# A change to a kernel

A Trainium2 kernel in raw Bass. Each change is traced through the code before it is run; then its result is given, and at the end why.

## The inputs

From the reference program:

~~~python
kernel_name = 'mk_xattn_ffn_d1_seqx_r2_7a18c0'
~~~

The reference program's inputs, by name, type and shape:

~~~text
x: float32 [16, 512, 512]
ctx_1024: float32 [16, 77, 512]
mask_Bx1xSxS2_ik0: int32 [16, 1, 512, 77]
L0_xattn_w_q: float32 [512, 512]
L0_xattn_b_q: float32 [512]
L0_xattn_w_k: float32 [512, 512]
L0_xattn_b_k: float32 [512]
L0_xattn_w_v: float32 [512, 512]
L0_xattn_b_v: float32 [512]
L0_xattn_w_out: float32 [512, 512]
L0_xattn_b_out: float32 [512]
L0_ffn_ln_gamma: float32 [512]
L0_ffn_ln_beta: float32 [512]
L0_ffn_fc1_q: int32 [512, 2048]
L0_ffn_fc1_scales: float32 [4, 2048]
L0_ffn_fc1_bias: float32 [2048]
L0_ffn_fc2_q: int32 [2048, 512]
L0_ffn_fc2_scales: float32 [16, 512]
L0_ffn_fc2_bias: float32 [512]
~~~

## The kernel

This version passes the check below. Parts that the changes do not touch are left out, as marked.

~~~python
from contextlib import ExitStack
import concourse.bass as bass
from concourse import mybir
F32 = mybir.dt.float32
F32R = mybir.dt.float32r
I32 = mybir.dt.int32
ALU = mybir.AluOpType
ACT = mybir.ActivationFunctionType
AX = mybir.AxisListType
P = 128
HI, LO = 0, 1
PASSES = ((HI, HI), (HI, LO), (LO, HI))
BATCH, SEQ, DM = 16, 512, 512
KEYS = 77
HEADS, DK = 16, 32
FF = 2048
EPS = 1e-5
ZERO_POINT = 128.0
SCALE = float(DK) ** -0.5
MASKED = -1.0e30
TT = SEQ // P
KT = DM // P
HG = P // DK
GK = HG * KEYS
NF = FF // P
CUTS = (0, 103, 206, GK)
CTX = BATCH * KEYS
CHUNK_B = 4
CHUNK = CHUNK_B * KEYS
LAST = BATCH - 1
LOADS = 4
def value_pieces():
    out = []
    for t in range(3):
        for j in range(HG):
            a, b = max(CUTS[t], j * KEYS), min(CUTS[t + 1], (j + 1) * KEYS)
            if a < b:
                out.append((t, a - CUTS[t], a - j * KEYS, b - a, j))
    return out
def wait(eng, sem, value):
    if isinstance(value, int) and value <= 0:
        return
    eng.wait_ge(sem, value)
def by_parity(b, par):
    return b - par if par else b
def one(ap, b):
    return ap[b:b + 1] if isinstance(b, int) else ap[bass.ds(b, 1)]
def keys_and_values(nc, outer, ctxT, wT, b_k, b_v, k_dram, v_dram, w_q, w_o, k_diag, v_diag):
    ROWS = [(r, min(P, CTX - r)) for r in range(0, CTX, P)]
    NR = len(ROWS)
    NC = BATCH // CHUNK_B
    with ExitStack() as ctx:
        def sb(name, shape, dt=F32):
            return ctx.enter_context(nc.sbuf_tensor(name, shape, dt))
        def sem(name):
            return ctx.enter_context(nc.semaphore(name))
# ... lines 57 to 66 left out
        bank = [ctx.enter_context(nc.psum_tensor(f"kv_bank{i}", [P, 512], F32)) for i in range(4)]
# ... lines 68 to 80 left out
        NK = NC * KT
        @block.sync
        def _(sp):
            def load_w(i):
                sp.dma_start(raw[i % 2][:, :, :], wT[i].rearrange("(k p) n -> p k n", p=P)).then_inc(w_in[i], 16)
            def load_ctx(c):
                sp.dma_start(ctx_raw[c % 2][:, :, :],
                             ctxT.rearrange("(k p) n -> p k n", p=P)[:, :, c * CHUNK:(c + 1) * CHUNK]
                             ).then_inc(c_in[c], 16)
            load_w(0)
            load_ctx(0)
            sp.dma_start(bk[:, :], b_k).then_inc(bias_in, 16)
            sp.dma_start(bv[:, :], b_v.partition_broadcast(P)).then_inc(bias_in, 16)
            load_ctx(1)
            load_w(1)
            for c in range(2, NC):
                sp.wait_ge(c_lo, c - 1)
                load_ctx(c)
            for i in range(2, 4):
                sp.wait_ge(w_lo, i - 1)
                load_w(i)
            for n in range(NK):
                c, g = n // KT, n % KT
                sp.wait_ge(k_lo, n + 1)
                for part in (HI, LO):
                    sp.dma_start(
                        k_dram[c * CHUNK_B:(c + 1) * CHUNK_B, :, part, g, :].rearrange("b p k -> p b k").bitcast(F32),
                        k_out[n % 2][:, part, :].rearrange("p (b k) -> p b k", k=KEYS).bitcast(F32),
                    ).then_inc(k_kept[n % 2], 16)
            for r, (row, rows) in enumerate(ROWS):
                sp.wait_ge(v_lo, r + 1)
                sp.dma_start(v_dram[row:row + rows, :].bitcast(F32),
                             v_out[r % 2][0:rows, :, :].rearrange("p t n -> p (t n)").bitcast(F32)
                             ).then_inc(v_kept[r % 2], 16)
            for i in range(2):
                sp.wait_ge(k_kept[i], 32 * (NK // 2))
                sp.wait_ge(v_kept[i], 16 * (NR // 2))
        @block.gpsimd
        def _(pool):
            nc.gpsimd.memset(k_diag[:, :, :, :].bitcast(F32), 0.0)
            nc.gpsimd.memset(v_diag[:, :, :, :, :].bitcast(F32), 0.0)
        @block.scalar
        def _(act):
            def hi_w(i):
                act.wait_ge(w_in[i], 16)
                nc.scalar.activation(split_to[i][:, HI, :, :], raw[i % 2][:, :, :], ACT.Copy,
                                     scale=factor[i]).then_inc(w_hi, 1)
            def hi_ctx(c):
                act.wait_ge(c_in[c], 16)
                nc.scalar.activation(ctx_s[:, HI, :, c * CHUNK:(c + 1) * CHUNK], ctx_raw[c % 2][:, :, :],
                                     ACT.Copy).then_inc(c_hi, 1)
            hi_w(0)
            hi_ctx(0)
            hi_ctx(1)
            hi_w(1)
            for c in range(2, NC):
                hi_ctx(c)
            act.wait_ge(bias_in, 32)
            for n in range(NK):
                c, g = n // KT, n % KT
                act.wait_ge(full, n + 1)
                if n >= 2:
                    act.wait_ge(k_kept[n % 2], 32 * (n // 2))
                nc.scalar.activation(k_out[n % 2][:, HI, :], bank[n % 4][:, 0:CHUNK], ACT.Identity,
                                     bias=bk[:, g:g + 1]).then_inc(k_hi, 1)
                if n in (4, 8):
                    hi_w(1 + n // 4)
            for r, (row, rows) in enumerate(ROWS):
                act.wait_ge(v_sum, r + 1)
                if r >= 2:
                    act.wait_ge(v_kept[r % 2], 16 * (r // 2))
                nc.scalar.activation(v_out[r % 2][0:rows, HI, :], v32[r % 2][0:rows, :], ACT.Copy).then_inc(v_hi, 1)
        @block.vector
        def _(dve):
            def lo_w(i):
                dve.wait_ge(w_hi, i + 1)
                nc.vector.scalar_tensor_tensor(
                    out=split_to[i][:, LO, :, :], in0=raw[i % 2][:, :, :], scalar=factor[i],
                    in1=split_to[i][:, HI, :, :].bitcast(F32), op0=ALU.mult, op1=ALU.subtract).then_inc(w_lo, 1)
            def lo_ctx(c):
                dve.wait_ge(c_hi, c + 1)
                cols = slice(c * CHUNK, (c + 1) * CHUNK)
                nc.vector.tensor_tensor(ctx_s[:, LO, :, cols], ctx_raw[c % 2][:, :, :],
                                        ctx_s[:, HI, :, cols].bitcast(F32), ALU.subtract).then_inc(c_lo, 1)
            lo_w(0)
            lo_ctx(0)
            lo_ctx(1)
            lo_w(1)
            for c in range(2, NC):
                lo_ctx(c)
            for n in range(NK):
                g = n % KT
                dve.wait_ge(k_hi, n + 1)
                nc.vector.scalar_tensor_tensor(
                    out=k_out[n % 2][:, LO, :], in0=bank[n % 4][:, 0:CHUNK], scalar=bk[:, g:g + 1],
                    in1=k_out[n % 2][:, HI, :].bitcast(F32), op0=ALU.add, op1=ALU.subtract).then_inc(k_lo, 1)
                if n in (4, 8):
                    lo_w(1 + n // 4)
            def lo_v(r):
                rows = ROWS[r][1]
                dve.wait_ge(v_hi, r + 1)
                nc.vector.tensor_tensor(v_out[r % 2][0:rows, LO, :], v32[r % 2][0:rows, :],
                                        v_out[r % 2][0:rows, HI, :].bitcast(F32), ALU.subtract).then_inc(v_lo, 1)
            for r, (row, rows) in enumerate(ROWS):
                dve.wait_ge(full, NK + r + 1)
                wait(dve, v_lo, r - 1)
                nc.vector.tensor_tensor(v32[r % 2][0:rows, :], bank[(NK + r) % 4][0:rows, :], bv[0:rows, :],
                                        ALU.add).then_inc(v_sum, 1)
                if r:
                    lo_v(r - 1)
            lo_v(NR - 1)
        @block.tensor
        def _(pe):
            for n in range(NK):
                c, g = n // KT, n % KT
                if n == 0:
                    pe.wait_ge(w_lo, 1)
                if g == 0:
                    pe.wait_ge(c_lo, c + 1)
                if n >= 4:
                    pe.wait_ge(k_lo, n - 3)
                for i, (s, m) in enumerate(PASSES):
                    for k in range(KT):
                        mm = nc.tensor.matmul(bank[n % 4][:, 0:CHUNK], w_k[:, s, k, g * P:(g + 1) * P],
                                              ctx_s[:, m, k, c * CHUNK:(c + 1) * CHUNK],
                                              start=(i == 0 and k == 0), stop=(i == 2 and k == KT - 1))
                mm.then_inc(full, 1)
            pe.wait_ge(w_lo, 2)
            for r, (row, rows) in enumerate(ROWS):
                if r < 4:
                    pe.wait_ge(k_lo, NK - 3 + r)
                else:
                    pe.wait_ge(v_sum, r - 3)
                for i, (s, m) in enumerate(PASSES):
                    for k in range(KT):
                        mm = nc.tensor.matmul(bank[(NK + r) % 4][0:rows, :], ctx_s[:, s, k, row:row + rows],
                                              w_v[:, m, k, :],
                                              start=(i == 0 and k == 0), stop=(i == 2 and k == KT - 1))
                mm.then_inc(full, 1)
def attention_order():
    work = [(f"Q{g}", 0) for g in range(KT)]
    tile = [(f"A{k}", b) for b in range(2) for k in range(KT)]
    for b in range(BATCH):
# ... lines 224 to 226 left out
        tile += [(f"T{g}{t}", b) for g in range(KT) for t in range(3)] + [(f"A{k}", b + 2) for k in range(KT)]
    work += [("O3", LAST - 1), ("V3", LAST)] + [(f"O{t}", LAST) for t in range(TT)]
    orders = {}
    for ring in (work, tile):
        orders.update({x: n for n, x in enumerate(x for x in ring if 0 <= x[1] < BATCH)})
    return orders
ORDER = attention_order()
PER_SEQ = {"Q": 12, "V": 12, "O": 12, "A": 16, "T": 16}
# ... lines 235 to 239 left out
def bank_of(what, b):
    return ORDER[(what, b if isinstance(b, int) else BATCH // 2)] % 2
def attention(nc, x, mask, b_q, b_o, ident_dram, k_dram, v_dram, x2_dram, w_q, w_o, k_diag, v_diag):
    with ExitStack() as ctx:
        def sb(name, shape, dt=F32):
            return ctx.enter_context(nc.sbuf_tensor(name, shape, dt))
        def sem(name):
            return ctx.enter_context(nc.semaphore(name))
# ... lines 248 to 271 left out
        score = ctx.enter_context(nc.psum_tensor("score", [P, TT, 512], F32))
        work = [ctx.enter_context(nc.psum_tensor(f"work{i}", [P, 512], F32)) for i in range(2)]
        tbank = [ctx.enter_context(nc.psum_tensor(f"tbank{i}", [P, 512], F32)) for i in range(2)]
# ... lines 275 to 288 left out
        def run(eng, start, body, end):
            start()
            body(0, 0)
            body(1, 1)
            with eng.Fori(1, BATCH // 2 - 1) as pair:
                body(pair * 2, 0)
                body(pair * 2 + 1, 1)
            body(BATCH - 2, 0)
            body(LAST, 1)
            end()
        def exists(b):
            return not isinstance(b, int) or 0 <= b < BATCH
        @block.sync
        def _(sp):
            def load_x(b):
                if exists(b):
                    if not (isinstance(b, int) and b == 0):
                        sp.wait_ge(t_full, ordinal("A3", b - 1) + 1)
                    sp.dma_start(x_sb[:, :, :], one(x, b).rearrange("o (t p) n -> (o p) t n", p=P)).then_inc(x_in, 16)
# ... lines 308 to 321 left out
            def load_v(b, par):
                if exists(b):
                    if not (isinstance(b, int) and b < 2):
                        sp.wait_ge(work_full, ordinal("V3", b - 2) + 1)
                    seqs = v_dram.rearrange("(b k) (m d) -> b k m d", k=KEYS, d=P)
# ... lines 327 to 342 left out
            def start():
                load_x(0)
                sp.dma_start(ident[:, :], ident_dram).then_inc(const_in, 16)
                sp.dma_start(bq_in[:, :], b_q).then_inc(const_in, 16)
                sp.dma_start(bo[:, :], b_o.partition_broadcast(P)).then_inc(const_in, 16)
                load_mask(0, 0)
                load_k(0, 0)
                load_x(1)
                load_k(1, 1)
                load_mask(1, 1)
                load_v(0, 0)
            def body(b, par):
                load_res(b - 1, 0)
                load_x(b + 2)
                load_res(b - 1, 1)
                load_res(b - 1, 2)
                load_k(b + 2, par)
                store_x2(b - 2, 3)
                load_v(b + 1, 1 - par)
                load_res(b - 1, 3)
                load_mask(b + 2, par)
                for t in range(3):
                    store_x2(b - 1, t)
            def end():
                store_x2(LAST - 1, 3)
                for t in range(TT):
                    load_res(LAST, t)
                for t in range(TT):
                    store_x2(LAST, t)
                for t in range(TT):
                    sp.wait_ge(x2_out[t], 16 * BATCH)
            run(sp, start, body, end)
        @block.gpsimd
        def _(pool):
            def finish_ln(b):
                if exists(b):
                    pool.wait_ge(var_done, b * 2 + 2)
                    wait(pool, xn_done, b * TT)
                    nc.gpsimd.tensor_tensor(rstd[:, :], var_eps[:, :], minus_half[:, :], ALU.pow).then_inc(rstd_done, 1)
                    pool.wait_ge(rstd_done, b + 1)
                    nc.gpsimd.tensor_tensor(shift[:, :], neg_mean[:, :], rstd[:, :], ALU.mult).then_inc(ln_done, 1)
# ... lines 384 to 393 left out
            def start():
                nc.gpsimd.memset(minus_half[:, :], -0.5).then_inc(half_set, 1)
                pool.wait_ge(half_set, 1)
                finish_ln(0)
                finish_ln(1)
                norm(0, 0)
                pool.wait_ge(const_in, 48)
            def body(b, par):
                norm(b, 1)
                add_bo(b - 1, 0)
                norm(b, 2)
                add_bo(b - 1, 1)
                norm(b, 3)
                finish_ln(b + 2)
                add_bo(b - 1, 2)
                norm(b + 1, 0)
                add_bo(b - 1, 3)
            def end():
                for t in range(TT):
                    add_bo(LAST, t)
            run(pool, start, body, end)
        @block.scalar
        def _(act):
            def make_xn(b, tiles):
                if exists(b):
                    act.wait_ge(ln_done, b + 1)
                    for t in tiles:
                        nc.scalar.activation(x_sb[:, t, :], x_sb[:, t, :], ACT.Identity,
                                             scale=rstd[:, t:t + 1], bias=shift[:, t:t + 1]).then_inc(xn_done, 1)
            def x_his(b, k):
                if exists(b):
                    act.wait_ge(t_full, ordinal(f"A{k}", b) + 1)
                    if k == 0 and exists(b - 1):
                        act.wait_ge(work_full, ordinal("Q3", b - 1) + 1)
                    nc.scalar.activation(xT[:, HI, k, :], tbank[bank_of(f"A{k}", b)][:, :],
# ... lines 429 to 445 left out
            def exps(b, g, t):
                if exists(b):
                    if t == 0:
                        act.wait_ge(peaked, b * KT + (g + 1))
                    for j in range(HG):
                        tile = prob[:, g, t, j * KEYS:(j + 1) * KEYS]
                        ins = nc.scalar.activation(tile, tile, ACT.Exp, scale=1.0,
                                                   bias=neg_peak[:, g, t * HG + j:t * HG + j + 1])
                    if t == TT - 1:
                        ins.then_inc(exp_done, 1)
            def a_his(b, par, g):
                if exists(b):
                    act.wait_ge(work_full, ordinal(f"V{g}", b) + 1)
                    if g == 0 and exists(b - 2):
                        act.wait_ge(work_full, ordinal("O3", b - 2) + 1)
                    nc.scalar.activation(aT[:, par, HI, g, :], work[bank_of(f"V{g}", b)][:, :],
                                         ACT.Copy).then_inc(a_hi, 1)
            def start():
                make_xn(0, range(TT))
                for k in range(KT):
                    x_his(0, k)
                act.wait_ge(bq_done, 1)
                for g in range(KT):
                    q_his(0, g)
                make_xn(1, range(TT))
                for t in range(TT):
                    exps(0, 0, t)
                for k in range(KT):
                    x_his(1, k)
                for t in range(TT):
                    exps(0, 1, t)
            def body(b, par):
                for g in range(KT):
                    eb, eg = (b, g + 2) if g < 2 else (b + 1, g - 2)
                    t_his(b, g, 0)
                    t_his(b, g, 1)
                    exps(eb, eg, 0)
                    exps(eb, eg, 1)
                    t_his(b, g, 2)
                    exps(eb, eg, 2)
                    q_his(b + 1, g)
                    if g == 2:
                        make_xn(b + 2, (0, 1))
                    exps(eb, eg, 3)
                    if g == 2:
                        make_xn(b + 2, (2, 3))
                    if g == 3:
                        for k in range(KT):
                            x_his(b + 2, k)
                    if g == 0:
                        a_his(b - 1, 1 - par, 3)
                    else:
                        a_his(b, par, g - 1)
            def end():
                a_his(LAST, 1, 3)
            run(act, start, body, end)
        @block.vector
        def _(dve):
            def token_stats(b, tiles):
                if exists(b):
                    if tiles[0] == 0:
                        dve.wait_ge(x_in, b * 16 + 16)
                        wait(dve, ln_done, b)
                    for t in tiles:
                        nc.vector.bn_stats(stats[:, t, :], x_sb[:, t, :]).then_inc(ln_own, 1)
# ... lines 511 to 540 left out
            def a_los(b, par, g):
                if exists(b):
                    dve.wait_ge(a_hi, b * KT + (g + 1))
                    nc.vector.tensor_tensor(aT[:, par, LO, g, :], work[bank_of(f"V{g}", b)][:, :],
                                            aT[:, par, HI, g, :].bitcast(F32), ALU.subtract).then_inc(work_free, 1)
# ... lines 546 to 557 left out
            def by_head(g):
                return prob[:, g, :, :].rearrange("p t (h k) -> p (t h) k", k=KEYS)
# ... lines 560 to 576 left out
            def start():
                nc.vector.memset(carrier[:, 0:1], 0.0)
                token_stats(0, range(TT))
                layernorm(0)
                dve.wait_ge(const_in, 48)
                nc.vector.tensor_scalar(bq[:, :], bq_in[:, :], SCALE, None, ALU.mult).then_inc(bq_done, 1)
                make_bias(0, 0)
                for k in range(KT):
                    x_los(0, k)
                dve.wait_ge(bq_done, 1)
                q_los(0, 0)
                q_los(0, 1)
                mask_scores(0, 0, 0)
                q_los(0, 2)
                peaks(0, 0)
                mask_scores(0, 0, 1)
                q_los(0, 3)
                token_stats(1, range(TT))
                layernorm(1)
                peaks(0, 1)
                mask_scores(0, 0, 2)
                peaks(0, 2)
                for k in range(KT):
                    x_los(1, k)
                totals(0, 0)
                totals(0, 1)
            def body(b, par):
                for g in range(KT):
                    t_los(b, g, 0)
                    t_los(b, g, 1)
                    if g == 0:
                        mask_scores(b, par, 3)
                    else:
                        mask_scores(b + 1, 1 - par, g - 1)
                    t_los(b, g, 2)
                    if g == 0:
                        peaks(b, 3)
                    else:
                        peaks(b + 1, g - 1)
                    q_los(b + 1, g)
                    if g == 3:
                        x_los(b + 2, 0)
                        x_los(b + 2, 1)
                    if g == 0:
                        project(b - 2, 3)
                        make_bias(b + 1, 1 - par)
                        token_stats(b + 2, (0, 1))
                        totals(b, 2)
                        a_los(b - 1, 1 - par, 3)
                    else:
                        project(b - 1, g - 1)
                        if g == 1:
                            token_stats(b + 2, (2, 3))
                            totals(b, 3)
                            layernorm(b + 2)
                        else:
                            totals(b + 1, g - 2)
                        if g == 3:
                            x_los(b + 2, 2)
                            x_los(b + 2, 3)
                        a_los(b, par, g - 1)
            def end():
                project(LAST - 1, 3)
                a_los(LAST, 1, 3)
                for t in range(TT):
                    project(LAST, t)
            run(dve, start, body, end)
        @block.tensor
        def _(pe):
# ... lines 646 to 660 left out
            def queries(b, g):
                if exists(b):
# ... lines 663 to 665 left out
                    for i, (s, m) in enumerate(PASSES):
                        for k in range(KT):
                            mm = nc.tensor.matmul(to[:, :], w_q[:, s, k, g * P:(g + 1) * P], xT[:, m, k, :],
                                                  start=(i == 0 and k == 0), stop=(i == 2 and k == KT - 1))
                    mm.then_inc(work_full, 1)
            def scores(b, par, g):
# ... lines 672 to 689 left out
            def weigh_values(b, par, g):
                if exists(b):
# ... lines 692 to 695 left out
                    for t in range(3):
                        n = CUTS[t + 1] - CUTS[t]
                        for i, (s, m) in enumerate(PASSES):
                            mm = nc.tensor.matmul(to[:, :], v_diag[0:n, par, t, s * KT + g, :],
                                                  pT[0:n, g % 2, m, t, :],
                                                  start=(t == 0 and i == 0), stop=(t == 2 and i == 2))
                    mm.then_inc(work_full, 1)
            def project(b, par, t):
                if exists(b):
                    to = free_bank(f"O{t}", b)
                    if t == 0:
                        pe.wait_ge(work_free, ordinal("V3", b) + 1)
                    for i, (s, m) in enumerate(PASSES):
                        for g in range(KT):
                            mm = nc.tensor.matmul(to[:, :], aT[:, par, s, g, t * P:(t + 1) * P], w_o[:, m, g, :],
                                                  start=(i == 0 and g == 0), stop=(i == 2 and g == KT - 1))
                    mm.then_inc(work_full, 1)
            def start():
                pe.wait_ge(const_in, 48)
                for k in range(KT):
                    transpose_x(0, k)
                queries(0, 0)
                queries(0, 1)
                scores(0, 0, 0)
                queries(0, 2)
                scores(0, 0, 1)
                queries(0, 3)
                scores(0, 0, 2)
                for k in range(KT):
                    transpose_x(1, k)
            def body(b, par):
                for g in range(KT):
                    transpose_p(b, g, 0)
                    transpose_p(b, g, 1)
                    if g == 0:
                        scores(b, par, 3)
                    else:
                        scores(b + 1, 1 - par, g - 1)
                    transpose_p(b, g, 2)
                    queries(b + 1, g)
                    if g == 0:
                        project(b - 2, par, 3)
                        weigh_values(b - 1, 1 - par, 3)
                    else:
                        if g == 3:
                            transpose_x(b + 2, 0)
                            transpose_x(b + 2, 1)
                        project(b - 1, 1 - par, g - 1)
                        if g == 3:
                            transpose_x(b + 2, 2)
                            transpose_x(b + 2, 3)
                        weigh_values(b, par, g - 1)
            def end():
                project(LAST - 1, 0, 3)
                weigh_values(LAST, 1, 3)
                for t in range(TT):
                    project(LAST, 1, t)
            run(pe, start, body, end)
def feed_forward(nc, x2_dram, out, ident_dram, gamma, beta, q1, s1, b1, q2, s2, b2):
    with ExitStack() as ctx:
        def sb(name, shape, dt=F32):
            return ctx.enter_context(nc.sbuf_tensor(name, shape, dt))
        def sem(name):
            return ctx.enter_context(nc.semaphore(name))
        ident = sb("ident3", [P, P])
        w1_at = nc.sbuf_base
        w1 = sb("w1", [P, KT, FF], F32R)
        w1_codes = nc.alloc_sbuf_tensor_at("w1_codes", [P, KT, FF], I32, offset=w1_at)
        w2_at = nc.sbuf_base
        w2 = sb("w2", [P, 2, NF, DM], F32R)
        w2_codes = nc.alloc_sbuf_tensor_at("w2_codes", [P, 2, NF, DM], I32, offset=w2_at)
        w2_f = nc.alloc_sbuf_tensor_at("w2_f", [P, 2, NF, DM], F32, offset=w2_at)
        hT = [sb(f"hT{i}", [P, 2, KT, SEQ], F32R) for i in range(2)]
        gam, bet = sb("gamma_col", [P, KT]), sb("beta_col", [P, KT])
        s1_col = sb("s1_col", [P, KT, NF])
        b1_col = sb("b1_col", [P, NF])
        b2_half = sb("b2_half", [P, DM])
        x2 = sb("x2", [P, 2, TT, DM])
        h = sb("h", [P, TT, DM])
        h_f = sb("h_f", [P, 2, SEQ])
        stats, mv = sb("stats3", [P, TT, 6]), sb("mv3", [P, TT, 2])
        var_eps, rstds = sb("var_eps3", [P, 2, TT]), sb("rstds", [P, 2, TT])
        neg_mean, minus_half = sb("neg_mean3", [P, TT]), sb("minus_half3", [P, 2, TT])
        carrier = sb("carrier3", [P, 2])
        h_scale, h_shift = rstds[:, 1, :], sb("h_shift", [P, TT])
        u_scale, u_shift = sb("u_scale", [P, TT]), sb("u_shift", [P, TT])
        y = sb("y", [P, 2, SEQ])
        th = sb("th", [P, 2, SEQ])
        a = sb("a", [P, 2, 2, SEQ], F32R)
        acc = ctx.enter_context(nc.psum_tensor("acc", [P, TT, 512], F32))
        g_bank = [ctx.enter_context(nc.psum_tensor(f"g_bank{k}", [P, 512], F32)) for k in range(KT)]
        const_in, b2_done = sem("const_in3"), sem("b2_done")
        w_in = [sem(f"w_in3_{i}") for i in range(LOADS)]
        w1_done, q_f, w_f, w2_hi, w2_lo = (sem(n) for n in ("w1_done", "q_f", "w_f", "w2_hi", "w2_lo"))
        x2_in = [sem(f"x2_in{i}") for i in range(2)]
        out_kept = [sem(f"out_kept{i}") for i in range(2)]
        half_set, own, var_done, rstd_done, ln_done = (
            sem(n) for n in ("half_set3", "ln_own3", "var_done3", "rstd_done3", "ln_done3"))
        h_done, r_done, res_done = sem("h_done"), sem("r_done"), sem("res_done")
        h_full, h_scaled, h_hi, h_lo = sem("h_full"), sem("h_scaled"), sem("h_hi"), sem("h_lo")
        g_full, y_begun, added, th_done, a_done, a_hi, a_lo = (
            sem(n) for n in ("g_full", "y_begun", "added", "th_done", "a_done", "a_hi3", "a_lo3"))
        f2_done, acc_full, out_ready = sem("f2_done"), sem("acc_full"), sem("out_ready")
        block = ctx.enter_context(nc.Block())
        AHEAD = 2
        ADDS = KT - 1
        NEXT_STATS = {2: (0, 1), 3: (2, 3)}
        NEXT_ROWS = {4: (0, 1), 5: (2, 3)}
        NEXT_RES = {6: (0, 1), 7: (2, 3)}
        NEXT_H = {8: 0, 9: 1, 11: 2, 13: 3}
        def run(eng, start, body, end):
            start()
            body(0, 0)
            body(1, 1)
            with eng.Fori(1, BATCH // 2 - 1) as pair:
                body(pair * 2, 0)
                body(pair * 2 + 1, 1)
            body(BATCH - 2, 0)
            body(LAST, 1)
            end()
        def exists(b):
            return not isinstance(b, int) or 0 <= b < BATCH
        def first(b):
            return isinstance(b, int) and b == 0
        def back(b, f, steps):
            return (b, f - steps) if f >= steps else (b - 1, f - steps + NF)
        @block.sync
        def _(sp):
            def load_x2(b, par):
                if exists(b):
                    if exists(b - 2):
                        sp.wait_ge(out_kept[par], by_parity(b, par) * (8 * TT))
                    sp.dma_start(x2[:, par, :, :], one(x2_dram, b).rearrange("o (t p) n -> (o p) t n", p=P)
                                 ).then_inc(x2_in[par], 16)
            def store(b, par):
                if exists(b):
                    for t in range(TT):
                        sp.wait_ge(out_ready, b * TT + (t + 1))
                        sp.dma_start(one(out, b)[:, t * P:(t + 1) * P, :].rearrange("o p n -> (o p) n"),
                                     x2[:, par, t, :]).then_inc(out_kept[par], 16)
            def load_w(f):
                if f >= LOADS:
                    sp.wait_ge(w2_lo, f - LOADS + 1)
                cols = slice(f * P, (f + 1) * P)
                sp.dma_start(w1_codes[:, :, cols], q1.rearrange("(k p) n -> p k n", p=P)[:, :, cols]
                             ).then_inc(w_in[f % LOADS], 16)
                sp.dma_start(w2_codes[:, LO, f, :], q2[cols, :]).then_inc(w_in[f % LOADS], 16)
                sp.dma_start(w2_f[:, HI, f, :], s2[f, :].partition_broadcast(P)).then_inc(w_in[f % LOADS], 16)
            def start():
                load_x2(0, 0)
                load_w(0)
                for to, of in ((ident, ident_dram), (gam, gamma), (bet, beta), (b1_col, b1)):
                    sp.dma_start(to[:, :], of).then_inc(const_in, 16)
                sp.dma_start(s1_col[:, :, :], s1).then_inc(const_in, 16)
                load_w(1)
                sp.dma_start(b2_half[:, :], b2.partition_broadcast(P)).then_inc(const_in, 16)
                load_w(2)
                load_x2(1, 1)
                for f in range(3, NF):
                    load_w(f)
            def body(b, par):
                if not first(b):
                    store(b - 1, 1 - par)
                    load_x2(b + 1, 1 - par)
            def end():
                store(LAST, 1)
                for i in range(2):
                    sp.wait_ge(out_kept[i], 8 * TT * BATCH)
            run(sp, start, body, end)
        @block.gpsimd
        def _(pool):
            def residual(b, par):
                if exists(b):
                    for t in range(TT):
                        pool.wait_ge(r_done, b * TT + (t + 1))
                        nc.gpsimd.tensor_tensor(x2[:, par, t, :], x2[:, par, t, :], b2_half[:, :],
                                                ALU.add).then_inc(res_done, 1)
            def finish_ln(b):
                if exists(b):
                    pool.wait_ge(var_done, b * 3 + 3)
                    wait(pool, r_done, b * TT)
                    nc.gpsimd.tensor_tensor(rstds[:, :, :], var_eps[:, :, :], minus_half[:, :, :],
                                            ALU.pow).then_inc(rstd_done, 1)
                    pool.wait_ge(rstd_done, b + 1)
                    nc.gpsimd.tensor_tensor(h_shift[:, :], neg_mean[:, :], h_scale, ALU.mult).then_inc(ln_done, 1)
                    nc.gpsimd.tensor_tensor(u_shift[:, :], neg_mean[:, :], rstds[:, 0, :], ALU.mult).then_inc(ln_done, 1)
                    nc.gpsimd.tensor_scalar(u_scale[:, :], rstds[:, 0, :], 1.0, None, ALU.add).then_inc(ln_done, 1)
            def dequantise(f):
                cols = slice(f * P, (f + 1) * P)
                pool.wait_ge(w_in[f % LOADS], 48 * (f // LOADS + 1))
                nc.gpsimd.tensor_scalar(w1[:, :, cols], w1_codes[:, :, cols], -ZERO_POINT, None,
                                        ALU.add).then_inc(w1_done, 1)
                w = w2_f[:, LO, f, :]
                nc.gpsimd.tensor_scalar(w, w2_codes[:, LO, f, :], -ZERO_POINT, None, ALU.add).then_inc(q_f, 1)
                pool.wait_ge(q_f, f + 1)
                nc.gpsimd.tensor_tensor(w, w, w2_f[:, HI, f, :], ALU.mult).then_inc(w_f, 1)
            def h_los(b, par):
                if exists(b):
                    for k in range(KT):
                        pool.wait_ge(h_hi, b * KT + (k + 1))
                        nc.gpsimd.tensor_tensor(hT[par][:, LO, k, :], h_f[:, k % 2, :],
                                                hT[par][:, HI, k, :].bitcast(F32), ALU.subtract).then_inc(h_lo, 1)
            def start():
                nc.gpsimd.memset(minus_half[:, :, :], -0.5).then_inc(half_set, 1)
                pool.wait_ge(half_set, 1)
                finish_ln(0)
                dequantise(0)
                h_los(0, 0)
                dequantise(1)
                pool.wait_ge(b2_done, 1)
            def body(b, par):
                if first(b):
                    for f in range(AHEAD, 2 * AHEAD):
                        dequantise(f)
                    residual(0, 0)
                    for f in range(2 * AHEAD, NF):
                        dequantise(f)
                        if f == 8:
                            finish_ln(1)
                else:
                    finish_ln(b + 1)
                residual(b + 1, 1 - par)
                h_los(b + 1, 1 - par)
            run(pool, start, body, lambda: None)
        @block.scalar
        def _(act):
            def make_h(b, par, tiles):
                if exists(b):
                    if tiles[0] == 0:
                        act.wait_ge(ln_done, b * 3 + 3)
                        if exists(b - 1):
                            act.wait_ge(h_full, b * KT)
                    for t in tiles:
                        nc.scalar.activation(h[:, t, :], x2[:, par, t, :], ACT.Identity,
                                             scale=rstds[:, 1, t:t + 1], bias=h_shift[:, t:t + 1]).then_inc(h_done, 1)
            def make_r(b, par, tiles):
                if exists(b):
                    for t in tiles:
                        act.wait_ge(h_done, b * TT + (t + 1))
                        nc.scalar.activation(x2[:, par, t, :], x2[:, par, t, :], ACT.Identity,
                                             scale=u_scale[:, t:t + 1], bias=u_shift[:, t:t + 1]).then_inc(r_done, 1)
            def h_his(b, par, k):
                if exists(b):
                    act.wait_ge(h_full, b * KT + (k + 1))
                    wait(act, h_lo, b * KT + (k - 1))
                    nc.scalar.activation(h_f[:, k % 2, :], g_bank[k][:, :], ACT.Identity,
                                         scale=gam[:, k:k + 1], bias=bet[:, k:k + 1]).then_inc(h_scaled, 1)
                    act.wait_ge(h_scaled, b * KT + (k + 1))
                    if k == 0 and exists(b - 2):
                        act.wait_ge(g_full, (b - 1) * (NF * KT))
                    nc.scalar.activation(hT[par][:, HI, k, :], h_f[:, k % 2, :], ACT.Copy).then_inc(h_hi, 1)
            def split_w(f):
                act.wait_ge(w_f, f + 1)
                nc.scalar.activation(w2[:, HI, f, :], w2_f[:, LO, f, :], ACT.Copy,
                                     scale=0.25).then_inc(w2_hi, 1)
            def begin(b, f):
                n = b * NF + f
                act.wait_ge(g_full, n * KT + 1)
                wait(act, a_lo, n - 1)
                nc.scalar.activation(y[:, f % 2, :], g_bank[0][:, :], ACT.Identity, scale=s1_col[:, 0, f:f + 1],
                                     bias=b1_col[:, f:f + 1]).then_inc(y_begun, 1)
            def tanh(b, f):
                n = b * NF + f
                act.wait_ge(added, (n + 1) * ADDS)
                nc.scalar.activation(th[:, f % 2, :], y[:, f % 2, :], ACT.Tanh, scale=0.5).then_inc(th_done, 1)
            def a_his(b, f):
                if exists(b):
                    n = b * NF + f
                    act.wait_ge(a_done, n + 1)
                    wait(act, f2_done, n - 1)
                    nc.scalar.activation(a[:, f % 2, HI, :], y[:, f % 2, :], ACT.Copy).then_inc(a_hi, 1)
            def start():
                act.wait_ge(const_in, 96)
                make_h(0, 0, range(TT))
                split_w(0)
                for k in range(KT):
                    h_his(0, 0, k)
                split_w(1)
                make_r(0, 0, range(TT))
            def body(b, par):
                for f in range(NF):
                    if f - 1 in NEXT_H:
                        h_his(b + 1, 1 - par, NEXT_H[f - 1])
                    begin(b, f)
                    a_his(*back(b, f, 1))
                    if first(b) and f + AHEAD < NF:
                        split_w(f + AHEAD)
                    if f in NEXT_ROWS:
                        make_h(b + 1, 1 - par, NEXT_ROWS[f])
                    if f in NEXT_RES:
                        make_r(b + 1, 1 - par, NEXT_RES[f])
                    tanh(b, f)
            def end():
                a_his(LAST, NF - 1)
            run(act, start, body, end)
        @block.vector
        def _(dve):
            def token_stats(b, par, tiles):
                if exists(b):
                    if tiles[0] == 0:
                        dve.wait_ge(x2_in[par], by_parity(b, par) * 8 + 16)
                        wait(dve, ln_done, b * 3)
                    for t in tiles:
                        nc.vector.bn_stats(stats[:, t, :], x2[:, par, t, :]).then_inc(own, 1)
            def layernorms(b):
                if exists(b):
                    dve.wait_ge(own, b * 8 + 4)
                    nc.vector.tensor_copy(carrier[:, 1:2], carrier[:, 0:1])
                    for t in range(TT):
                        nc.vector.bn_aggr(mv[:, t, :], stats[:, t, :]).then_inc(own, 1)
                    mean, var = mv[:, :, 0], mv[:, :, 1]
                    dve.wait_ge(own, b * 8 + 8)
                    nc.vector.tensor_scalar(var_eps[:, 0, :], var, EPS, None, ALU.add).then_inc(var_done, 1)
                    nc.vector.tensor_scalar(var_eps[:, 1, :], var, 1.0 + EPS, EPS * EPS,
                                            ALU.mult, ALU.add).then_inc(var_done, 1)
                    nc.vector.tensor_scalar(neg_mean[:, :], mean, -1.0, None, ALU.mult).then_inc(var_done, 1)
            def split_w(f):
                dve.wait_ge(w2_hi, f + 1)
                nc.vector.scalar_tensor_tensor(out=w2[:, LO, f, :], in0=w2_f[:, LO, f, :], scalar=0.25,
                                               in1=w2[:, HI, f, :].bitcast(F32),
                                               op0=ALU.mult, op1=ALU.subtract).then_inc(w2_lo, 1)
            def add_group(b, f, k):
                n = b * NF + f
                dve.wait_ge(g_full, n * KT + (k + 1))
                if k == 1:
                    dve.wait_ge(y_begun, n + 1)
                else:
                    dve.wait_ge(added, n * ADDS + (k - 1))
                nc.vector.scalar_tensor_tensor(out=y[:, f % 2, :], in0=g_bank[k][:, :], scalar=s1_col[:, k, f:f + 1],
                                               in1=y[:, f % 2, :], op0=ALU.mult, op1=ALU.add).then_inc(added, 1)
            def activate(b, f):
                if exists(b):
                    dve.wait_ge(th_done, b * NF + (f + 1))
                    nc.vector.scalar_tensor_tensor(out=y[:, f % 2, :], in0=th[:, f % 2, :], scalar=1.0,
                                                   in1=y[:, f % 2, :], op0=ALU.add, op1=ALU.mult).then_inc(a_done, 1)
            def a_los(b, f):
                if exists(b):
                    dve.wait_ge(a_hi, b * NF + (f + 1))
                    nc.vector.tensor_tensor(a[:, f % 2, LO, :], y[:, f % 2, :], a[:, f % 2, HI, :].bitcast(F32),
                                            ALU.subtract).then_inc(a_lo, 1)
            def outputs(b, par, tiles):
                if exists(b):
                    for t in tiles:
                        if t < TT - 1:
                            dve.wait_ge(acc_full, b * (TT - 1) + (t + 1))
                        else:
                            dve.wait_ge(f2_done, b * NF + NF)
                        dve.wait_ge(res_done, b * TT + (t + 1))
                        nc.vector.tensor_tensor(x2[:, par, t, :], acc[:, t, :], x2[:, par, t, :],
                                                ALU.add).then_inc(out_ready, 1)
            def start():
                nc.vector.memset(carrier[:, 0:1], 0.0)
                dve.wait_ge(const_in, 96)
                token_stats(0, 0, range(TT))
                layernorms(0)
                nc.vector.tensor_scalar(b2_half[:, :], b2_half[:, :], 0.5, None, ALU.mult).then_inc(b2_done, 1)
                split_w(0)
                split_w(1)
            def body(b, par):
                for f in range(NF):
                    activate(*back(b, f, 1))
                    if f == 2:
                        outputs(b - 1, 1 - par, (0, 1))
                    add_group(b, f, 1)
                    a_los(*back(b, f, 1))
                    if f == 2:
                        outputs(b - 1, 1 - par, (2, 3))
                    add_group(b, f, 2)
                    if first(b) and f + AHEAD < NF:
                        split_w(f + AHEAD)
                    add_group(b, f, 3)
                    if f in NEXT_STATS:
                        token_stats(b + 1, 1 - par, NEXT_STATS[f])
                    if f == max(NEXT_STATS):
                        layernorms(b + 1)
            def end():
                activate(LAST, NF - 1)
                a_los(LAST, NF - 1)
                outputs(LAST, 1, range(TT))
            run(dve, start, body, end)
        @block.tensor
        def _(pe):
            def transpose_h(b, k):
                if exists(b):
                    if k == 0:
                        pe.wait_ge(h_done, b * TT + TT)
                    for t in range(TT):
                        mm = nc.tensor.transpose(g_bank[k][:, t * P:(t + 1) * P], h[:, t, k * P:(k + 1) * P],
                                                 ident[:, :])
                    mm.then_inc(h_full, 1)
            def group_used(b, f, k):
                if k == 0:
                    wait(pe, y_begun, b * NF + (f + 1))
                else:
                    wait(pe, added, (b * NF + f) * ADDS + k)
            def fc1(b, par, f):
                if f == 0:
                    pe.wait_ge(h_lo, b * KT + KT)
                if first(b):
                    pe.wait_ge(w1_done, f + 1)
                for k in range(KT):
                    group_used(*back(b, f, 1), k)
                    if f and NEXT_H.get(f - 1) == k and exists(b + 1):
                        pe.wait_ge(h_scaled, (b + 1) * KT + (k + 1))
                    for part in (HI, LO):
                        mm = nc.tensor.matmul(g_bank[k][:, :], w1[:, k, f * P:(f + 1) * P], hT[par][:, part, k, :],
                                              start=(part == HI), stop=(part == LO))
                    mm.then_inc(g_full, 1)
            def fc2(b, f):
                if not exists(b):
                    return
                n = b * NF + f
                pe.wait_ge(a_lo, n + 1)
                if first(b):
                    pe.wait_ge(w2_lo, f + 1)
                for t in range(TT):
                    if f == 0 and exists(b - 1):
                        pe.wait_ge(out_ready, b * TT + (t - 3))
                    for i, (s, m) in enumerate(PASSES):
                        mm = nc.tensor.matmul(acc[:, t, :], a[:, f % 2, s, t * P:(t + 1) * P], w2[:, m, f, :],
                                              start=(f == 0 and i == 0), stop=(f == NF - 1 and i == 2))
                    if f == NF - 1 and t < TT - 1:
                        mm.then_inc(acc_full, 1)
                mm.then_inc(f2_done, 1)
            def start():
                pe.wait_ge(const_in, 96)
                for k in range(KT):
                    transpose_h(0, k)
            def body(b, par):
                for f in range(NF):
                    fc1(b, par, f)
                    fc2(*back(b, f, 2))
                    if f in NEXT_H and exists(b + 1):
                        group_used(b, f, NEXT_H[f])
                        transpose_h(b + 1, NEXT_H[f])
            def end():
                fc2(LAST, NF - 2)
                fc2(LAST, NF - 1)
            run(pe, start, body, end)
def xattn_ffn(nc, x, ctxT, mask, wqT, b_q, wkT, b_k, wvT, b_v, woT, b_o, ident, gamma, beta, q1, s1, b1, q2, s2, b2,
              out):
    k_dram = nc.dram_tensor("k_kept_dram", (BATCH, P, 2, KT, KEYS), F32R, kind="Internal").ap()
    v_dram = nc.dram_tensor("v_kept_dram", (CTX, 2 * DM), F32R, kind="Internal").ap()
    x2_dram = nc.dram_tensor("x2_kept_dram", (BATCH, SEQ, DM), F32, kind="Internal").ap()
    with ExitStack() as ctx:
        w_q = ctx.enter_context(nc.sbuf_tensor("w_q", [P, 2, KT, DM], F32R))
        w_o = ctx.enter_context(nc.sbuf_tensor("w_o", [P, 2, KT, DM], F32R))
        k_diag = ctx.enter_context(nc.sbuf_tensor("k_diag", [P, 2, 2 * KT, GK], F32R))
        v_diag = ctx.enter_context(nc.sbuf_tensor("v_diag", [P, 2, 3, 2 * KT, P], F32R))
        keys_and_values(nc, ctx, ctxT, (wkT, wvT, wqT, woT), b_k, b_v, k_dram, v_dram, w_q, w_o, k_diag, v_diag)
        attention(nc, x, mask, b_q, b_o, ident, k_dram, v_dram, x2_dram, w_q, w_o, k_diag, v_diag)
    feed_forward(nc, x2_dram, out, ident, gamma, beta, q1, s1, b1, q2, s2, b2)
def kernel(x, ctx_1024, mask_Bx1xSxS2_ik0, L0_xattn_w_q, L0_xattn_b_q, L0_xattn_w_k, L0_xattn_b_k, L0_xattn_w_v,
           L0_xattn_b_v, L0_xattn_w_out, L0_xattn_b_out, L0_ffn_ln_gamma, L0_ffn_ln_beta, L0_ffn_fc1_q,
           L0_ffn_fc1_scales, L0_ffn_fc1_bias, L0_ffn_fc2_q, L0_ffn_fc2_scales, L0_ffn_fc2_bias):
    import numpy as np
    import concourse.bacc as bacc
    from concourse.bass_utils import run_bass_kernel_spmd
    def column(v):
        return np.asarray(v).reshape(-1, P).T
    arrays = {
        "x": x,
        "ctxT": np.asarray(ctx_1024).reshape(CTX, DM).T,
        "mask": np.asarray(mask_Bx1xSxS2_ik0).reshape(BATCH, SEQ, KEYS),
        "wqT": np.asarray(L0_xattn_w_q).T,
        "b_q": column(L0_xattn_b_q),
        "wkT": np.asarray(L0_xattn_w_k).T,
        "b_k": column(L0_xattn_b_k),
        "wvT": np.asarray(L0_xattn_w_v).T,
        "b_v": L0_xattn_b_v,
        "woT": np.asarray(L0_xattn_w_out).T,
        "b_o": L0_xattn_b_out,
        "identity": np.eye(P, dtype=np.float32),
        "gamma": column(L0_ffn_ln_gamma),
        "beta": column(L0_ffn_ln_beta),
        "fc1_q": L0_ffn_fc1_q,
        "fc1_scales": np.asarray(L0_ffn_fc1_scales).reshape(KT, NF, P).transpose(2, 0, 1),
        "fc1_bias": column(L0_ffn_fc1_bias),
        "fc2_q": L0_ffn_fc2_q,
        "fc2_scales": L0_ffn_fc2_scales,
        "fc2_bias": L0_ffn_fc2_bias,
    }
    nc = bacc.Bacc("TRN2", target_bir_lowering=False, num_devices=1)
    given, args = {}, []
    for name, a in arrays.items():
        a = np.ascontiguousarray(a)
        given[f"in_{name}"] = a
        args.append(nc.dram_tensor(f"in_{name}", a.shape, mybir.dt.from_np(a.dtype), kind="ExternalInput").ap())
    out = nc.dram_tensor("out_x", (BATCH, SEQ, DM), F32, kind="ExternalOutput").ap()
    xattn_ffn(nc, *args, out)
    return run_bass_kernel_spmd(nc, [given], core_ids=[0]).results[0]["out_x"]
~~~

## The check

Each version is built for the chip and then run in the instruction-level simulator with its race detector on. The run must end, and the outputs must be finite and agree with the reference within bounds. A version can fail by a data race, a semaphore race, a deadlock, NaN or inf, wrong values, a read of memory that it has not written, or a refusal by the build. The simulator fills memory that was never written with NaN and refuses most reads of bytes that still belong to an earlier tile.

## Change 1, to the kernel above

~~~diff
--- before.py
+++ after.py
@@ -799,10 +799,11 @@
         block = ctx.enter_context(nc.Block())
         AHEAD = 2
         ADDS = KT - 1
-        NEXT_STATS = {2: (0, 1), 3: (2, 3)}
-        NEXT_ROWS = {4: (0, 1), 5: (2, 3)}
-        NEXT_RES = {6: (0, 1), 7: (2, 3)}
-        NEXT_H = {8: 0, 9: 1, 11: 2, 13: 3}
+        NEXT_STATS = {4: 0, 5: 1, 6: 2, 7: 3}
+        NEXT_ROWS = {8: (0, 1), 9: (2, 3)}
+        NEXT_H = {10: 0, 11: 1, 12: 2, 13: 3}
+        NEXT_RES = {12: (0, 1), 13: (2, 3)}
+        H_EARLY = (0, 1)
         def run(eng, start, body, end):
             start()
             body(0, 0)
@@ -910,12 +911,12 @@
                     residual(0, 0)
                     for f in range(2 * AHEAD, NF):
                         dequantise(f)
-                        if f == 8:
+                        if f == AHEAD + min(NEXT_ROWS):
                             finish_ln(1)
                 else:
                     finish_ln(b + 1)
+                h_los(b + 1, 1 - par)
                 residual(b + 1, 1 - par)
-                h_los(b + 1, 1 - par)
             run(pool, start, body, lambda: None)
         @block.scalar
         def _(act):
@@ -955,9 +956,9 @@
                 nc.scalar.activation(y[:, f % 2, :], g_bank[0][:, :], ACT.Identity, scale=s1_col[:, 0, f:f + 1],
                                      bias=b1_col[:, f:f + 1]).then_inc(y_begun, 1)
             def tanh(b, f):
-                n = b * NF + f
-                act.wait_ge(added, (n + 1) * ADDS)
-                nc.scalar.activation(th[:, f % 2, :], y[:, f % 2, :], ACT.Tanh, scale=0.5).then_inc(th_done, 1)
+                if exists(b):
+                    act.wait_ge(added, (b * NF + (f + 1)) * ADDS)
+                    nc.scalar.activation(th[:, f % 2, :], y[:, f % 2, :], ACT.Tanh, scale=0.5).then_inc(th_done, 1)
             def a_his(b, f):
                 if exists(b):
                     n = b * NF + f
@@ -974,18 +975,21 @@
                 make_r(0, 0, range(TT))
             def body(b, par):
                 for f in range(NF):
-                    if f - 1 in NEXT_H:
+                    if f - 1 in NEXT_H and NEXT_H[f - 1] not in H_EARLY:
                         h_his(b + 1, 1 - par, NEXT_H[f - 1])
                     begin(b, f)
+                    tanh(*back(b, f, 1))
                     a_his(*back(b, f, 1))
+                    if f in NEXT_H and NEXT_H[f] in H_EARLY:
+                        h_his(b + 1, 1 - par, NEXT_H[f])
                     if first(b) and f + AHEAD < NF:
                         split_w(f + AHEAD)
                     if f in NEXT_ROWS:
                         make_h(b + 1, 1 - par, NEXT_ROWS[f])
                     if f in NEXT_RES:
                         make_r(b + 1, 1 - par, NEXT_RES[f])
-                    tanh(b, f)
             def end():
+                tanh(LAST, NF - 1)
                 a_his(LAST, NF - 1)
             run(act, start, body, end)
         @block.vector
@@ -1053,19 +1057,23 @@
                 split_w(1)
             def body(b, par):
                 for f in range(NF):
+                    if f == 2:
+                        outputs(b - 1, 1 - par, (2,))
+                    add_group(b, f, 1)
+                    if f == 2:
+                        outputs(b - 1, 1 - par, (3,))
                     activate(*back(b, f, 1))
-                    if f == 2:
-                        outputs(b - 1, 1 - par, (0, 1))
-                    add_group(b, f, 1)
+                    add_group(b, f, 2)
+                    if f == 1:
+                        outputs(b - 1, 1 - par, (0,))
                     a_los(*back(b, f, 1))
-                    if f == 2:
-                        outputs(b - 1, 1 - par, (2, 3))
-                    add_group(b, f, 2)
+                    if f == 1:
+                        outputs(b - 1, 1 - par, (1,))
                     if first(b) and f + AHEAD < NF:
                         split_w(f + AHEAD)
                     add_group(b, f, 3)
                     if f in NEXT_STATS:
-                        token_stats(b + 1, 1 - par, NEXT_STATS[f])
+                        token_stats(b + 1, 1 - par, (NEXT_STATS[f],))
                     if f == max(NEXT_STATS):
                         layernorms(b + 1)
             def end():
@@ -1117,6 +1125,10 @@
                     if f == NF - 1 and t < TT - 1:
                         mm.then_inc(acc_full, 1)
                 mm.then_inc(f2_done, 1)
+            def next_h(b, f):
+                if exists(b + 1):
+                    group_used(b, f, NEXT_H[f])
+                    transpose_h(b + 1, NEXT_H[f])
             def start():
                 pe.wait_ge(const_in, 96)
                 for k in range(KT):
@@ -1124,10 +1136,11 @@
             def body(b, par):
                 for f in range(NF):
                     fc1(b, par, f)
+                    if f in NEXT_H and NEXT_H[f] in H_EARLY:
+                        next_h(b, f)
                     fc2(*back(b, f, 2))
-                    if f in NEXT_H and exists(b + 1):
-                        group_used(b, f, NEXT_H[f])
-                        transpose_h(b + 1, NEXT_H[f])
+                    if f in NEXT_H and NEXT_H[f] not in H_EARLY:
+                        next_h(b, f)
             def end():
                 fc2(LAST, NF - 2)
                 fc2(LAST, NF - 1)
~~~

### Trace

1. The hunks, in order, all in `feed_forward`.
- Tables: stats at f=4..7 (one tile each), `make_h` at 8 and 9, `NEXT_H` {10:0, 11:1, 12:2, 13:3}, `make_r` at 12 and 13, new `H_EARLY = (0, 1)`.
- Pool: `finish_ln(1)` moves behind `dequantise(10)` (2 + 8); `h_los` now precedes `residual`.
- `tanh`: gains an `exists` guard, same count on `added`.
- ACT body: `tanh` runs one f late, after `begin`; `h_his` 0 and 1 run in their own f; `end` gains the last `tanh`.
- DVE body: `activate` goes behind `add_group(b, f, 1)`, `a_los` behind `add_group(b, f, 2)`; `outputs` tiles 0 and 1 at f=1, 2 and 3 at f=2; `token_stats` gets a 1-tuple.
- PE: new `next_h`; for k=0,1 it runs before `fc2`, for k=2,3 after it.
No tensor, semaphore or shape is added.

2. Weight preparation in body(0). Can `finish_ln(1)` block Pool for ever? It waits `var_done` 6, which `layernorms(1)` gives at DVE f=7. DVE f=7 first runs `split_w(9)`, needing `w2_hi` 10, so ACT `split_w(9)` at f=7 and `w_f` 10 from `dequantise(9)`. That lies before `dequantise(10)`. `load_w(10)` needs `w2_lo` 7, DVE f=4. PE at f=7 needs `w1_done` 8. ACT f=8 runs `split_w(10)` before `make_h(1)`, needing `w_f` 11, which Pool gives before it enters `finish_ln(1)`. After that Pool runs `dequantise(11)`, wanted by ACT only at f=9. Its wait for `r_done` 4 is met by `make_r(0)` in `start`. No cycle.

3. `token_stats(b+1)`. At f=4 the tile is 0, so `tiles[0] == 0` holds and waits `x2_in` and `ln_done` (b+1)*3; tiles 1..3 follow on the same queue. `own` rises by 4, then `bn_aggr` by 4, matching `b * 8 + 4` and `b * 8 + 8`. The x2 load for b+1 follows `store(b-1)`, which needs `out_ready` through tile 3, given at DVE f=2. That precedes f=4.

4. The moved `tanh`: can ACT, DVE and PE lock? ACT at f: `begin(f)` waits `g_full` for f, group 0, and `a_lo` n-1, i.e. `a_los(f-2)`, at DVE iteration f-1. That iteration's `activate(f-2)` waits on `tanh(f-2)`, and its `a_los(f-2)` on `a_his(f-2)`; both are at ACT iteration f-1. `tanh(f-1)` then waits `added` for all three adds of f-1, DVE iteration f-1. `a_his(f-1)` waits `a_done`: DVE iteration f runs `add_group(f,1)` first, which needs `y_begun` for f, already given by `begin(f)`, then `activate(f-1)`. Its `f2_done` wait is met by `fc2(f-3)`, PE iteration f-1. The chain always runs backwards.

5. The same at the batch seam, b=1, f=0 (n=16). `begin(1,0)` waits `g_full` 65 and `a_lo` 15. PE `fc1(1,0)` waits `h_lo` 8 and, for the banks, `y_begun` 16 and `added` up to 48, all from f=15. `a_lo` 15 is `a_los(0,14)`, DVE f=15. Then `tanh(0,15)` waits `added` 48. DVE's `add_group(1,0,1)` needs only `begin`. For b=0, `back(0,0,1)` is (-1,15), so `exists` skips it. In `end`, `tanh(LAST, 15)` precedes `a_his`, and DVE's `end` consumes both. In the loop, b=pair*2-1 takes part only in linear expressions, as `activate` already uses.

6. Buffers under the shift. Is `th[f%2]` overwritten while `activate(f-2)` reads it? `tanh(f)` comes after `begin(f+1)`, whose `a_lo` wait covers `a_los(f-1)`, later on DVE than `activate(f-2)`; ACT also waited `a_done` of f-2 in `a_his(f-2)`. Is `y[f%2]` rewritten early? `begin(f)` waits for `a_los(f-2)`, which itself follows `a_hi`, `a_done` and `th_done` of f-2, so every reader is finished. `a[f%2]` HI waits `f2_done` n-1, the `fc2` two trips back, and LO follows `a_hi`. The adds of f touch the other half of `y` than `activate(f-1)` and `a_los(f-1)`. The second and third adds each wait on the previous `added`.

7. `outputs` at f=1. DVE waits `acc_full` (b-1)*3+1, issued by `fc2(b-1,15)` on PE at f=1, after `fc1(b,1)`. That `fc1` needs only the reads of f=0. `fc2(b-1,15)` needs `a_lo` for (b-1,15), and `a_los(b-1,15)` is at DVE f=0. So tile 0 arrives, then tile 1. Could the read collide with PE? `acc[:, t, :]` is 512 fp32, one 2 KiB bank per t; while DVE reads bank t=0, PE writes the others. The Trainium skill's PSUM page counts a collision by bank and quadrant, so separate banks are clean. `fc2(b,0)` waits `out_ready` b*TT+t-3 per tile before rewriting, and the four `out_ready` increments still come in tile order. Tile 3 waits `f2_done`, which PE f=1 completes; `res_done` for b-1 was met by Pool's earlier `residual`.

8. Early transposes, f=10. PE: `fc1(b,10)`, then `group_used(b,10,0)` waits `y_begun` of f=10; `transpose_h` waits `h_done` (b+1)*4+4, from `make_h` at ACT f=8 and 9. ACT at f=10 passes `begin`, `tanh(9)` and `a_his(9)` (its `f2_done` is `fc2(7)`, PE f=9), then `h_his(0)` takes `h_full`. Neither needs PE's delayed `fc2(8)`. `fc1(b,11)` waits `h_scaled` for k=0 through `NEXT_H.get(f - 1)` before overwriting `g_bank[0]`.

f=11: PE waits `added` n*3+1, DVE `add_group(11,1)`, which needs ACT `begin(11)`: group 0 of `fc1(11)` and `a_los(9)`, DVE f=10. `a_his(10)` needs `fc2(8)`, PE f=10. Then `h_his(1)`. `fc1(12)` waits for its scaling.

9. Late transposes. f=12: `fc2(10)` needs `a_los(10)`, DVE f=11, whose `a_his(10)` precedes `h_his(1)` on ACT. `next_h` waits `added` n*3+2; `add_group(12,2)` follows `activate(11)`, fed by `tanh(11)` at ACT f=12. ACT then runs `h_his(2)` at the top of f=13, and `fc1(13)` waits on it only at k=2. f=13: all three adds, then `h_his(3)` at ACT f=14, awaited by `fc1(14)` at k=3. The two conditions split k=0..3 without repeat or gap.

10. `h_f`, `hT`, `h` and Pool. For b=0, `h_his(1,·)` waits `h_lo` 3, 4, 5, 6, which frees each `h_f[k%2]`. `h_lo` 5 and 6 come from `h_los(1)`, now ahead of `residual(1)`. This order matters: `make_r` tiles 2 and 3 come after `h_his(2)`, so a leading `residual` would have stopped; with the new order `h_los` waits on `h_hi` alone. Pool reaches it once `dequantise(15)` is done, which needs `w2_lo` 12, DVE f=9. `hT[1-par]` waits `g_full` b*64 at k=0, so `fc1(b-1)` has finished reading. `make_h` waits `h_full` (b+1)*4 before replacing `h`.

11. x2 and the scalars. `make_r` waits `h_done`, so `make_h` has read x2; the stats read precedes `ln_done`. `finish_ln(b+2)` waits `r_done` (b+2)*4, so `rstds`, `u_scale` and `u_shift` are free. `residual` waits `r_done` per tile.

12. Weighing. The riskiest new accesses are the `g_bank[0]` and `g_bank[1]` transposes ahead of `fc2`; `group_used` before and the `h_scaled` wait in `fc1` after close them. The Pool order that could hang was swapped to match `make_r`. The arithmetic and accumulation flags are unchanged, and no fault was found in the hunks. The left-out lines belong to earlier phases and are unchanged. The forecast is a pass.

Verdict before the run: it passes the check (chance of passing: 92 in 100).

### Result

The version passed the check.

## Why change 1 passed

A near version deadlocked:

~~~text
DeadlockException: Deadlock detected!
simulate(): machine quiescent with 11 timeline(s) still parked — deadlock:
  Core 0: ACT waits for PL, PL waits for DVE, DVE waits for ACT.
  The program has branches, so an instruction said to be still to come may never run.
  Core 0: ACT is stuck at I-5684 (Activation, kernel.py:950): w_f (Sem171) is 9 and must be >= 10. PL I-5394 (TensorTensor, kernel.py:892) would add 1, but comes 7 instructions after I-5384, where PL is stuck; 6 more instructions would add to it.
[cut]
~~~

From that version to this one:

~~~diff
--- before.py
+++ after.py
@@ -912,5 +912,5 @@
                     for f in range(2 * AHEAD, NF):
                         dequantise(f)
-                        if f == 8:
+                        if f == AHEAD + min(NEXT_ROWS):
                             finish_ln(1)
                 else:
~~~

The change could most easily have broken in body(0), where Pool's `finish_ln(1)` sits among the `dequantise` calls. `finish_ln(1)` waits `var_done` 6, which `layernorms(1)` gives at DVE f=7, because `max(NEXT_STATS)` is now 7. Before that, DVE runs `split_w(f + AHEAD)` up to `split_w(9)`, which waits for ACT's `split_w(9)` and so for `w_f` 10 from `dequantise(9)`.

`if f == AHEAD + min(NEXT_ROWS):` gives 2 + 8 = 10, so `dequantise(9)` and `dequantise(10)` are both issued before Pool stops. ACT's f=8 `split_w(10)` also precedes `make_h(1)`.

The near version kept `if f == 8:`. Pool then stopped after `dequantise(8)`, with `w_f` at 9. The message shows this: ACT stuck with `w_f (Sem171) is 9 and must be >= 10`, the increment coming from a Pool TensorTensor 7 instructions after the stuck one, and the cycle ACT, PL, DVE. The message does not name the semaphore Pool waits on, but it says that PL waits for DVE, and between `dequantise(8)` and the last TensorTensor of `dequantise(9)` the only semaphore Pool waits on that DVE raises is `var_done`. The deciding rule shows in the message's "comes 7 instructions after I-5384, where PL is stuck": each queue runs in order, and a wait stops everything behind it. In the passing kernel before the change `layernorms(1)` was at f=3, needing only `split_w(5)`, so 8 was late enough.

On a chip. No chip run of this version is shown, and a pass in the simulator leaves that open.

The trace in hindsight. The forecast was right. Step 2 decided it: it follows `var_done` 6 to DVE f=7, `split_w(9)` and `w_f` 10, and places `dequantise(9)` before the wait. Step 12, though, names the `g_bank[0]` and `g_bank[1]` transposes as riskiest, whereas the near version broke at step 2's place. One sentence of step 5 is too narrow: `add_group(1,0,1)` needs not only `begin` but also `g_full` 66, which PE gives after waiting on `h_lo` 8 and on f=15, so the conclusion stands. Recounted: `w2_lo` 7 for `load_w(10)` comes at DVE f=4, `w2_lo` 12 for `load_w(15)` at f=9, `g_full` 65 and `added` 48 at the seam hold. The pass settles, for the simulator, the `tanh` seam and the early transposes. No step rests on left-out lines.

To carry over. When a schedule change moves a producer later on one engine, check each in-order queue that waits for it: work the producer needs first must be issued ahead of that wait.
